# A change to a kernel

A Trainium2 kernel in raw Bass. Each change is traced through the code before it is run; then its result is given, and at the end why.

## The inputs

The reference program's inputs, by name, type and shape:

~~~text
x: int32 [8, 512]
L0_tok_W: float32 [8000, 192]
L0_attn_time_decay: float32 [192]
L0_attn_time_first: float32 [192]
L0_attn_time_mix_k: float32 [1, 1, 192]
L0_attn_time_mix_v: float32 [1, 1, 192]
L0_attn_time_mix_r: float32 [1, 1, 192]
L0_attn_Wk: float32 [192, 192]
L0_attn_Wv: float32 [192, 192]
L0_attn_Wr: float32 [192, 192]
L0_attn_Wo: float32 [192, 192]
L0_ffn_w_router: float32 [4, 192]
L0_ffn_gamma1: float32 [192]
L0_ffn_beta1: float32 [192]
L0_ffn_w1: float32 [1344, 192]
L0_ffn_b1: float32 [1344]
L0_ffn_w2: float32 [384, 960]
L0_ffn_b2: float32 [384]
L1_attn_ln1_w: float32 [192]
L1_attn_ln1_b: float32 [192]
L1_attn_ln2_w: float32 [192]
L1_attn_ln2_b: float32 [192]
L1_attn_in_proj_w: float32 [902, 192]
L1_attn_conv_w: float32 [512, 4]
L1_attn_conv_b: float32 [512]
L1_attn_dt_bias: float32 [6]
L1_attn_A_log: float32 [6]
L1_attn_D_skip: float32 [6]
L1_attn_ssm_norm_w: float32 [384]
L1_attn_out_proj_w: float32 [192, 384]
L1_attn_fc1_w: float32 [768, 192]
L1_attn_fc2_w: float32 [192, 384]
L1_ffn_Wr: float32 [192, 8]
L1_ffn_w1: float32 [8, 192, 768]
L1_ffn_w3: float32 [8, 192, 768]
L1_ffn_w2: float32 [8, 768, 192]
L1_ffn_s1: float32 [192, 768]
L1_ffn_s3: float32 [192, 768]
L1_ffn_s2: float32 [768, 192]
~~~

## The kernel

This version passes the check below. Parts that the changes do not touch are left out, as marked.

~~~python
from contextlib import ExitStack, contextmanager
import concourse.bass as bass
from concourse import mybir
ALU = mybir.AluOpType
ACT = mybir.ActivationFunctionType
F32 = mybir.dt.float32
BF16 = mybir.dt.bfloat16
I32 = mybir.dt.int32
AX_X = mybir.AxisListType.X
P = 128
C = 192
CH = C // 2
B, T = 8, 512
# ... lines 14 to 47 left out
    def sb(name, shape, dt=F32):
        return ctx.enter_context(nc.sbuf_tensor(name, shape, dt))
# ... lines 50 to 54 left out
def bc(ap, n):
    return ap.unsqueeze(len(ap.shape)).broadcast_to([*ap.shape, n])
def setup_constants(kit):
    nc = kit.nc
    sb = tile_maker(nc, kit.ctx)
# ... lines 60 to 76 left out
def ln_stats(dve, src, stats, mv, var_eps, eps):
# ... lines 78 to 83 left out
    return dve.tensor_scalar(var_eps[:, :], mv[:, :, 1], float(eps), None, ALU.add)
# ... lines 85 to 88 left out
        last = dve.tensor_scalar(out[:, j, :], src[:, j, :], mv[:, j, 0:1], rstd[:, j:j + 1],
                                 ALU.subtract, ALU.mult)
    return last
def embed_and_time_mix(kit, a):
    nc = kit.nc
    with kit.phase() as ctx:
        sb, ps = tile_maker(nc, ctx), psum_maker(nc, ctx)
        tokens = sb("tokens", [P, NB], I32)
# ... lines 97 to 99 left out
        row_of = sb("row_of", [P, NB], I32)
        row_now = sb("row_now", [P, U, J], I32)
# ... lines 102 to 139 left out
        counted = (h0_ready, rstd_ready, xn_ready, xT_psum, xT_ready, mixed_ready, proj_psum, proj_read,
# ... lines 141 to 143 left out
        def _(sp):
            for s in counted:
# ... lines 146 to 153 left out
        def _(pool):
            pool.wait_ge(rows_ready, 1)
            with pool.Fori(0, TURNS) as t:
# ... lines 157 to 172 left out
        def _(dve):
# ... lines 174 to 180 left out
            dve.tensor_scalar(tok_tmp[:, :], tok_f[:, :], 0.0, None, ALU.is_ge)
            dve.tensor_scalar(in_vocab[:, :], tok_f[:, :], float(VOCAB), None, ALU.is_lt)
            dve.tensor_scalar(tok_f[:, :], tok_f[:, :], 0.0, float(VOCAB - 1), ALU.max, ALU.min)
# ... lines 184 to 186 left out
            with dve.Fori(0, TURNS) as t:
# ... lines 188 to 210 left out
                for u in range(U):
                    dve.drain()
                    need(dve, proj_read, t, 3 * U, 3 * u + 0)
                    for c in range(2):
                        dve.tensor_tensor_scan(omax[:, c, 1:T + 1], decay[:, c:c + 1].broadcast_to([CH, T]),
# ... lines 216 to 239 left out
                    dve.drain()
                    dve.tensor_tensor(den[:, :, :], ea, qden[:, :, 0:T], ALU.mult)
                    dve.tensor_tensor(num[:, :, :], ea, pnum[:, :, 0:T], ALU.mult)
                    dve.drain()
                    dve.tensor_tensor(den[:, :, :], den[:, :, :], eb, ALU.add)
                    dve.tensor_tensor(num[:, :, :], num[:, :, :], bv[:, :, :], ALU.add)
                    dve.drain()
                    dve.reciprocal(den[:, :, :], den[:, :, :])
                    dve.tensor_tensor(num[:, :, :], num[:, :, :], gate[:, u], ALU.mult)
                    dve.drain()
                    need(dve, out_psum, t, U, u, ago=U)
                    dve.tensor_tensor(z[:, u], num[:, :, :], den[:, :, :], ALU.mult).then_inc(z_ready, 1)
                for u in range(U):
                    need(dve, out_psum, t, U, u)
                    dve.tensor_tensor(kit.h[:, bass.ds(t * (U * J) + u * J, J), :], ps_o[:, :, 0:C], h0[:, u],
                                      ALU.add).then_inc(h_written, 1)
        @block.tensor
        def _(pe):
            pe.wait_ge(loaded, 96)
            with pe.Fori(0, TURNS) as t:
                for u in range(U):
                    need(pe, xn_ready, t, U, u)
                    need(pe, xT_ready, t, U, u, ago=1)
                    for j in range(J):
                        for c in range(2):
                            last = pe.transpose(ps_t[0:CH, c, j * P:(j + 1) * P], xn[:, u, j, c * CH:(c + 1) * CH],
                                                kit.ident[:, :])
                    last.then_inc(xT_psum, 1)
                for u in range(U):
                    need(pe, mixed_ready, t, U, u)
                    for o in range(3):
                        need(pe, proj_read, t, 3 * U, 3 * u + o, ago=2)
                        for m in range(2):
                            for c in range(2):
                                last = pe.matmul(ps_p[0:CH, (u + o) % 2, m, :], wkvr[:, o, c, m * CH:(m + 1) * CH],
                                                 mixed[:, u, o, c, :], start=c == 0, stop=c == 1)
                        last.then_inc(proj_psum, 1)
                for u in range(U):
                    need(pe, z_ready, t, U, u)
                    need(pe, h_written, t, U, u, ago=1)
                    for j in range(J):
                        for c in range(2):
                            last = pe.matmul(ps_o[:, j, 0:C], z[:, u, c, j * P:(j + 1) * P], wo[:, c, :],
                                             start=c == 0, stop=c == 1)
                    last.then_inc(out_psum, 1)
        @block.scalar
        def _(act):
            with act.Fori(0, TURNS) as t:
                for u in range(U):
                    need(act, xT_psum, t, U, u)
                    need(act, mixed_ready, t, U, u, ago=U)
                    act.activation(xT[:, u, :, 1:T + 1], ps_t[0:CH, :, :], ACT.Copy).then_inc(xT_ready, 1)
                for u in range(U):
                    for o in range(3):
                        need(act, proj_psum, t, 3 * U, 3 * u + o)
                        if o == 0:
                            need(act, z_ready, t, U, u, ago=U)
                        act.activation((kT, vT, gate)[o][:, u], ps_p[0:CH, (u + o) % 2, :, :],
                                       ACT.Sigmoid if o == 2 else ACT.Copy).then_inc(proj_read, 1)
                for u in range(U):
                    need(act, gaps_ready, t, U, u)
                    act.activation(gap_lo[:, u], gap_lo[:, u], ACT.Exp)
                    act.activation(gap_hi[:, u], gap_hi[:, u], ACT.Exp, scale=-1.0).then_inc(exps_ready, 1)
EXPERTS0 = 4
# ... lines 304 to 329 stand in the diff
    R = B * EXPERTS0
    with kit.phase() as ctx:
        sb, ps = tile_maker(nc, ctx), psum_maker(nc, ctx)
        stats = sb("b_stats", [P, U, J, 6])
        mv = sb("b_mv", [P, U, J, 2])
        var_eps = sb("b_var_eps", [P, U, J])
        rstd = sb("b_rstd", [P, U, J])
        xn = sb("b_xn", [P, U, J, C])
        xT = sb("b_xT", [CH, U, 2, T])
        w_router = sb("w_router", [CH, 2, EXPERTS0])
        probs = sb("probs", [P, NB, EXPERTS0])
        prob_rows = sb("prob_rows", [P, J, B, EXPERTS0])
        peak = sb("peak", [P, NB])
        mass = sb("mass", [P, NB])
        score = sb("score", [R, T])
        mark = sb("mark", [R, T])
        tie = sb("tie", [R, T])
        tie_rank = sb("tie_rank", [R, T])
# ... lines 348 to 356 stand in the diff
        ps_l = ps("b_ps_l", [P, U, 512])
        ps_s = ps("b_ps_s", [R, J, P])
        ps_b = ps("b_ps_b", [P, 2, J, R])
        (loaded, var_ready, rstd_ready, xn_ready, x1_kept, xT_psum, xT_ready, logit_psum, logit_read, shifted,
         exp_ready, probs_ready, score_psum, taken_ready, taken_psum) = (
            kit.sem("b_" + n) for n in (
                "loaded var_ready rstd_ready xn_ready x1_kept xT_psum xT_ready logit_psum logit_read shifted "
                "exp_ready probs_ready score_psum taken_ready taken_psum").split())
        counted = (var_ready, rstd_ready, xn_ready, x1_kept, xT_psum, xT_ready, logit_psum, logit_read)
        block = ctx.enter_context(nc.Block())
        @block.sync
        def _(sp):
            for s in counted:
                sp.sem_inc(s, U)
            sp.dma_start(w_router[:, :, :], a["w_router"]).then_inc(loaded, 16)
        @block.gpsimd
        def _(pool):
            with pool.Fori(0, TURNS) as t:
                for u in range(U):
                    need(pool, var_ready, t, U, u)
                    ln_rstd(kit, pool, rstd[:, u, :], var_eps[:, u, :]).then_inc(rstd_ready, 1)
                for u in range(U):
                    need(pool, xn_ready, t, U, u)
                    kit.apart(pool)
                    pool.tensor_copy(x1[:, bass.ds(t * (U * J) + u * J, J), :], xn[:, u]).then_inc(x1_kept, 1)
        @block.vector
        def _(dve):
            dve.memset(ones[:, :], 1.0)
            with dve.Fori(0, TURNS) as t:
                for u in range(U):
                    dve.drain()
                    ln_stats(dve, kit.h[:, bass.ds(t * (U * J) + u * J, J), :], stats[:, u], mv[:, u],
                             var_eps[:, u], 1e-5).then_inc(var_ready, 1)
                for u in range(U):
                    need(dve, rstd_ready, t, U, u)
                    need(dve, xT_psum, t, U, u, ago=U)
                    need(dve, x1_kept, t, U, u, ago=U)
                    ln_apply(dve, xn[:, u], kit.h[:, bass.ds(t * (U * J) + u * J, J), :], mv[:, u],
                             rstd[:, u]).then_inc(xn_ready, 1)
                for u in range(U):
                    need(dve, logit_psum, t, U, u)
                    dve.tensor_copy(probs[:, bass.ds(t * (U * J) + u * J, J), :], ps_l[:, u, 0:J * EXPERTS0].rearrange(
                        "p (j e) -> p j e", j=J)).then_inc(logit_read, 1)
            dve.drain()
            dve.tensor_reduce(peak[:, :], probs[:, :, :], AX_X, ALU.max)
            dve.drain()
            dve.tensor_tensor(probs[:, :, :], probs[:, :, :], bc(peak[:, :], EXPERTS0), ALU.subtract).then_inc(shifted, 1)
            dve.wait_ge(exp_ready, 1)
            dve.tensor_reduce(mass[:, :], probs[:, :, :], AX_X, ALU.add)
            dve.drain()
            dve.reciprocal(mass[:, :], mass[:, :])
            dve.drain()
            dve.tensor_tensor(prob_rows[:, :, :, :].rearrange("p j b e -> p b j e"),
                              probs[:, :, :].rearrange("p (b j) e -> p b j e", j=J),
                              bc(mass[:, :].rearrange("p (b j) -> p b j", j=J), EXPERTS0), ALU.mult)\
               .then_inc(probs_ready, 1)
# ... lines 413 to 419 stand in the diff
            dve.drain()
            dve.tensor_scalar(room[:, :], count[:, :], -1.0, float(CAP0), ALU.mult, ALU.add)
            dve.tensor_tensor_scan(tie_rank[:, :], ones[:, :], tie[:, :], 0.0, ALU.mult, ALU.add)
            dve.drain()
            dve.scalar_tensor_tensor(out=tie[:, :], in0=tie_rank[:, :], scalar=room[:, :], in1=tie[:, :],
                                     op0=ALU.is_le, op1=ALU.mult)
            dve.drain()
            dve.tensor_tensor(taken[:, 0, :], mark[:, :], tie[:, :], ALU.add)
            dve.drain()
            dve.tensor_tensor(taken[:, 1, :], taken[:, 0, :], score[:, :], ALU.mult).then_inc(taken_ready, 1)
            dve.wait_ge(taken_psum, 1)
            for e in reversed(range(EXPERTS0)):
                for w in range(2):
                    src = ps_b[:, w, :, :].rearrange("p j (b e) -> p b j e", e=EXPERTS0)[:, :, :, e]
                    dst = bands[:, w, :, e].rearrange("p (b j) -> p b j", j=J)
                    if e == EXPERTS0 - 1:
                        dve.tensor_copy(dst, src)
                    else:
                        dve.tensor_tensor(dst, src, bands[:, w, :, e + 1].rearrange("p (b j) -> p b j", j=J), ALU.add)
                dve.drain()
        @block.tensor
        def _(pe):
            pe.wait_ge(loaded, 16)
            with pe.Fori(0, TURNS) as t:
                for u in range(U):
                    need(pe, xn_ready, t, U, u)
                    need(pe, xT_ready, t, U, u, ago=1)
                    for j in range(J):
                        for c in range(2):
                            last = pe.transpose(ps_t[0:CH, c, j * P:(j + 1) * P], xn[:, u, j, c * CH:(c + 1) * CH],
                                                kit.ident[:, :])
                    last.then_inc(xT_psum, 1)
                for u in range(U):
                    need(pe, xT_ready, t, U, u)
                    need(pe, logit_read, t, U, u, ago=U)
                    for j in range(J):
                        for c in range(2):
                            last = pe.matmul(ps_l[:, u, j * EXPERTS0:(j + 1) * EXPERTS0], xT[:, u, c, j * P:(j + 1) * P],
                                             w_router[:, c, :], start=c == 0, stop=c == 1)
                    last.then_inc(logit_psum, 1)
            pe.wait_ge(probs_ready, 1)
            for j in range(J):
                last = pe.transpose(ps_s[:, j, :], prob_rows[:, j].rearrange("p b e -> p (b e)"), kit.ident[:, :])
            last.then_inc(score_psum, 1)
            pe.wait_ge(taken_ready, 1)
            for w in range(2):
                for j in range(J):
                    last = pe.transpose(ps_b[:, w, j, :], taken[:, w, j * P:(j + 1) * P], kit.ident[0:R, 0:R])
            last.then_inc(taken_psum, 1)
        @block.scalar
        def _(act):
            with act.Fori(0, TURNS) as t:
                for u in range(U):
                    need(act, xT_psum, t, U, u)
                    need(act, logit_psum, t, U, u, ago=U)
                    act.activation(xT[:, u], ps_t[0:CH, :, :], ACT.Copy).then_inc(xT_ready, 1)
            act.wait_ge(shifted, 1)
            act.activation(probs[:, :, :], probs[:, :, :], ACT.Exp).then_inc(exp_ready, 1)
HEADS, HD = 12, C // 12
MLP = 4 * C
FC1_TILES = MLP // P
QSCALE = HD ** -0.5
G3 = HEADS // 4
# ... lines 483 to 531 left out
def moe_attention_ffn(kit, a, x1, bands):
    nc = kit.nc
    with kit.phase() as ctx:
        sb, ps = tile_maker(nc, ctx), psum_maker(nc, ctx)
# ... lines 536 to 586 left out
        def _(sp):
            sp.dma_start(gamma[:, :], a["gamma1"].broadcast_to([P, C])).then_inc(loaded, 16)
            sp.dma_start(beta[:, :], a["beta1"].broadcast_to([P, C])).then_inc(loaded, 16)
            sp.dma_start(b2[:, :, :], a["b2"].broadcast_to([P, 2, C])).then_inc(loaded, 16)
# ... lines 591 to 599 left out
        def _(pool):
            def finish_y(t):
# ... lines 602 to 605 left out
                pool.tensor_tensor(y[:, :, 0:C], y[:, :, 0:C], gamma[:, :].unsqueeze(1).broadcast_to([P, J, C]), ALU.mult)
                pool.drain()
                pool.tensor_tensor(y[:, :, 0:C], y[:, :, 0:C], beta[:, :].unsqueeze(1).broadcast_to([P, J, C]), ALU.add)
# ... lines 609 to 620 left out
            def stack(t):
                for j in range(J):
# ... lines 623 to 630 left out
                    pool.tensor_copy(qs[:, :, 0:3, :], q_part[:, :, 0:1, :].broadcast_to([P, HEADS, 3, HD]))
                    pool.tensor_copy(qs[:, :, 3:5, :], q_part[:, :, 1:2, :].broadcast_to([P, HEADS, 2, HD]))
# ... lines 633 to 649 left out
        def _(dve):
# ... lines 651 to 711 left out
            def o_copy(t, k):
# ... lines 713 to 716 left out
                dve.tensor_tensor(o[:, 2 * k:2 * k + 2, :], bank(key).rearrange("p (m n) -> p m n", m=2)[:, :, 0:C],
                                  b2[:, 0:1, :].broadcast_to([P, 2, C]), ALU.add).then_inc(w_by_dve, 1)
# ... lines 719 to 795 left out
        def _(pe):
# ... lines 797 to 854 left out
            def scores(t, n):
# ... lines 856 to 928 left out
            def turn(t):
                prev, ahead = t > 0, t + 1 < B
                for n in range(NS):
                    scores(t, n)
# ... lines 933 to 1063 left out
NH, HP = 6, DI // 6
# ... lines 1065 to 1076 left out
        last, first = t >= 0, t + 1 < B
# ... lines 1078 to 1097 left out
def state_space_block(kit, a):
    nc = kit.nc
    with kit.phase() as ctx:
        sb, ps = tile_maker(nc, ctx), psum_maker(nc, ctx)
        R = J * NH
# ... lines 1103 to 1118 left out
        pick = sb("pick", [3 * 32, R, P], BF16)
        unpick = sb("unpick", [3 * 32, R, P], BF16)
        pick_half = sb("pick_half", [3 * 32, R, HP], BF16)
# ... lines 1122 to 1152 left out
        seg = sb("seg", [P, R, P])
# ... lines 1154 to 1181 left out
        def count(k, t, i):
# ... lines 1183 to 1186 left out
        def _(sp):
            for dst, src in ((lnw[:, :, :], a["ln12"]), (wz[:, :, :], a["wz"]),
                             (wx[:, :, :], a["wx"]), (conv_w[:, :, :], a["conv_w"]), (conv_b[:, :], a["conv_b"]),
                             (dt_bias[:, :], a["dt_bias"].broadcast_to([P, NH])),
                             (neg_a[:, :], a["a_log"].broadcast_to([P, NH])),
# ... lines 1192 to 1202 left out
        def _(pool):
# ... lines 1204 to 1208 left out
            def make():
# ... lines 1210 to 1215 left out
                pool.affine_select(out=upto[:, :], in_=ones[:, :], compare_op=ALU.is_ge, fill=0.0, base=0,
                                   pattern=[[1, P]], channel_multiplier=-1).then_inc(made, 1)
                pool.affine_select(out=past[:, :], in_=ones[:, :], compare_op=ALU.is_ge, fill=0.0, base=-1,
                                   pattern=[[-1, P]], channel_multiplier=1).then_inc(made, 1)
                pool.affine_select(out=after16[:, :, :], in_=after16[:, :, :], compare_op=ALU.is_ge, fill=LOWEST_LOG,
                                   base=0, pattern=[[0, 4], [1, P]], channel_multiplier=-1).then_inc(made, 1)
                for w in range(3):
                    for n, (dst, one) in enumerate(((pick, 1.0), (unpick, -1.0), (pick_half, 1.0))):
                        if w > 0:
                            pool.wait_ge(made, 9 + 3 * (w - 1) + n)
                        pool.affine_select(out=dst[:, :, :], in_=dst[:, :, :], compare_op=ALU.not_equal, fill=one,
                                           base=32 * w, pattern=[[1, R], [0, dst.shape[2]]], channel_multiplier=-1)\
                            .then_inc(made, 1)
            def turn(t):
# ... lines 1230 to 1237 left out
                if begins:
                    u = t + 1
                    for j in range(J):
                        pool.wait_ge(by_dve["xt"], count("xt", u, j))
# ... lines 1242 to 1248 left out
        def _(dve):
# ... lines 1250 to 1269 left out
            def step_1(t):
                key = ("dt", t, 0)
                dve.wait_ge(w_psum, place[key] + 1)
                dve.tensor_tensor(dt[:, :, :], bank(key)[:, 0:R].rearrange("p (j h) -> p j h", j=J),
                                  dt_bias[:, :].unsqueeze(1).broadcast_to([P, J, NH]), ALU.add).then_inc(by_dve["dt"], 1)
# ... lines 1275 to 1289 left out
            def step_3(t):
# ... lines 1291 to 1300 left out
                dve.tensor_tensor(dt_d[:, :, :], dt[:, :, :], neg_a[:, :].unsqueeze(1).broadcast_to([P, J, NH]), ALU.mult)
                dve.drain()
                dve.tensor_scalar(log_a[:, :, 0:R], dt_d[:, :, :].rearrange("p j h -> p (j h)").unsqueeze(1)
                                  .broadcast_to([P, 3, R]), LOWEST_LOG, None, ALU.max).then_inc(log_ready, 1)
# ... lines 1305 to 1316 left out
            def conv_tile(t, i):
                m = XORDER[i]
                dve.wait_ge(by_act["x"], count("x", t, i))
# ... lines 1320 to 1326 left out
            def times_cb(t, j):
                dve.wait_ge(by_act["cb"], count("cb", t, 0))
                dve.wait_ge(by_act["row"], count("row", t, (NH * j + NH - 1) // 4))
                here = seg[:, NH * j:NH * j + NH, :]
                dve.tensor_tensor(here, here, cb[:, j:j + 1, :].broadcast_to([P, NH, P]), ALU.mult).then_inc(mt_ready, 1)
            def times_c(t, j):
                dve.wait_ge(c_moved, 32 * (t + 1))
                dve.wait_ge(by_act["ec"], count("ec", t, j))
                dve.tensor_tensor(spread_c[:, j], spread_c[:, j], c_twice[:, (j + 1) * P:(j + 2) * P].unsqueeze(1)
                                  .broadcast_to([P, KD, P]), ALU.mult).then_inc(spread_ready, 1)
# ... lines 1337 to 1353 left out
            def gated(t, m):
                if m == 0:
                    dve.wait_ge(y_psum, J * t + J)
                dve.wait_ge(by_act["z"], count("z", t, m))
# ... lines 1358 to 1361 left out
            def mean_square(t):
                dve.wait_ge(by_act["sq"], count("sq", t, J - 1))
# ... lines 1364 to 1384 left out
            def times_gate(t, m):
                key = ("a", t, m)
                dve.wait_ge(w_psum, place[key] + 1)
                dve.wait_ge(by_act["g"], count("g", t, m))
# ... lines 1389 to 1443 left out
            dve.memset(log_a[:, :, R:32], 0.0)
# ... lines 1445 to 1455 left out
        def _(pe):
            def free(key):
                n = place[key]
                if n >= SHARES:
                    k, t, i = order[n - SHARES]
                    for read in (by_act, by_dve):
                        if k in read:
                            pe.wait_ge(read[k], count(k, t, i))
# ... lines 1464 to 1473 left out
            def steps(t):
                key = ("dt", t, 0)
                pe.wait_ge(by_act["y"], count("y", t, 1))
# ... lines 1477 to 1489 left out
            def running_sums(t):
# ... lines 1491 to 1493 left out
                flat = log_a[:, 0, 0:R]
                pe.matmul(bank(key)[:, 0:R], ones[:, :], flat, start=True, stop=True)
                pe.matmul(bank(key)[:, R:2 * R], past[:, :], flat, start=True, stop=True)
# ... lines 1497 to 1509 left out
            def spread_plain(t, n):
                key = ("ec", t, n)
                free(key)
                flat = pick_half[:, :, :].rearrange("p r d -> p (r d)")
                for m in range(KD):
                    r = NH * (n + 1) + 2 * m
                    last = pe.matmul(bank(key)[:, m * P:(m + 1) * P], flat[:, r * HP:(r + 2) * HP], parts[:, :],
# ... lines 1517 to 1542 left out
            def new_state(t, j):
                key = ("new", t, j)
                if j == 0:
                    pe.wait_ge(by_act["bt"], count("bt", t, 0))
# ... lines 1547 to 1554 left out
            def chunk(t, j):
                pe.wait_ge(mt_ready, J * t + j + 1)
                pe.wait_ge(by_dve["xt"], count("xt", t, j))
# ... lines 1558 to 1584 left out
            def output(k, t, half):
                key = (k, t, half)
                src, w = (yy, w_out) if k == "out" else (f, wf2)
                if k == "o":
                    pe.wait_ge(by_dve["a"], count("a", t, KD - 1))
# ... lines 1590 to 1596 left out
            def hidden(k, t, m):
                key = (k, t, m)
                if k == "g" and m == 0:
                    pe.wait_ge(by_act["y2"], count("y2", t, 1))
# ... lines 1601 to 1659 left out
        def _(act):
# ... lines 1661 to 1686 left out
            def squares(t, j):
# ... lines 1688 to 1692 left out
                act.activation(got, got, ACT.Square, accum_out=ms[:, j:j + 1]).then_inc(by_act["sq"], 1)
            def decay(t):
# ... lines 1695 to 1699 left out
                for i in range(2):
                    here = slice(i * DS, (i + 1) * DS)
                    act.activation(whole[here], bank(key)[here, 0:R].rearrange("p (j m i) -> p j m i", j=J, m=KD)[:, :, :, i],
                                   ACT.Exp)
                act.activation(to_end[:, :, :].rearrange("p j h -> p (j h)"), bank(key)[:, R:2 * R], ACT.Exp)\
# ... lines 1705 to 1777 left out
CAP = 1280
SLOTS = E8 * CAP
NOWHERE = float(1 << 20)
LO = P // E8
HALF = P // 2
CW = C + HALF
class SharedExpert:
    def __init__(self, kit, a, x1, ctx, batch0):
        sb, ps = tile_maker(kit.nc, ctx), psum_maker(kit.nc, ctx)
# ... lines 1787 to 1799 left out
        self.counted = (self.x_ready, self.xT_psum, self.xT_ready, self.g_psum, self.g_ready, self.u_psum,
                        self.f_ready, self.o_psum, self.h_done) = [
            kit.sem(n + m) for m in "x_ready xT_psum xT_ready g_psum g_ready u_psum f_ready o_psum h_done".split()]
    def sync(self, sp):
        for x in self.counted:
# ... lines 1805 to 1823 left out
    def tensor(self, pe):
# ... lines 1825 to 1854 left out
        with pe.Fori(1, self.turns) as t:
            turn(t)
        outputs(self.turns - 1, 0)
    def scalar(self, act):
        with act.Fori(0, self.turns) as t:
# ... lines 1860 to 1869 left out
def norm_and_router(kit, a, x1, logits):
    nc = kit.nc
    with kit.phase() as ctx:
        sb, ps = tile_maker(nc, ctx), psum_maker(nc, ctx)
# ... lines 1874 to 1892 left out
        def _(pool):
            with pool.Fori(0, TURNS) as t:
# ... lines 1895 to 1904 left out
        def _(dve):
            with dve.Fori(0, TURNS) as t:
                for u in range(U):
                    dve.drain()
                    ln_stats(dve, kit.h[:, bass.ds(t * (U * J) + u * J, J), :], stats[:, u], mv[:, u],
                             var_eps[:, u], 1e-5).then_inc(s["var_ready"], 1)
                for u in range(U):
                    need(dve, s["rstd_ready"], t, U, u)
                    need(dve, s["xT_psum"], t, U, u, ago=U)
                    need(dve, s["x1_kept"], t, U, u, ago=U)
                    ln_apply(dve, xn[:, u], kit.h[:, bass.ds(t * (U * J) + u * J, J), :], mv[:, u],
                             rstd[:, u]).then_inc(s["xn_ready"], 1)
                for u in range(U):
                    need(dve, s["logit_psum"], t, U, u)
                    dve.tensor_copy(logits[:, bass.ds(t * (U * J) + u * J, J), :],
                                    ps_l[:, u, 0:J * E8].rearrange("p (j e) -> p j e", j=J)).then_inc(s["logit_read"], 1)
        @block.tensor
        def _(pe):
            pe.wait_ge(loaded, 16)
            with pe.Fori(0, TURNS) as t:
                for u in range(U):
                    need(pe, s["xn_ready"], t, U, u)
                    need(pe, s["xT_ready"], t, U, u, ago=U)
                    for j in range(J):
                        for c in range(2):
                            last = pe.transpose(ps_t[0:CH, u, c, j * P:(j + 1) * P], xn[:, u, j, c * CH:(c + 1) * CH],
                                                kit.ident[:, :])
                    last.then_inc(s["xT_psum"], 1)
                for u in range(U):
                    need(pe, s["xT_ready"], t, U, u)
                    need(pe, s["logit_read"], t, U, u, ago=U)
                    for j in range(J):
                        for c in range(2):
                            last = pe.matmul(ps_l[:, u, j * E8:(j + 1) * E8], xT[:, u, c, j * P:(j + 1) * P],
                                             wr[:, c, :], start=c == 0, stop=c == 1)
                    last.then_inc(s["logit_psum"], 1)
        @block.scalar
        def _(act):
            with act.Fori(0, TURNS) as t:
                for u in range(U):
                    need(act, s["xT_psum"], t, U, u)
                    need(act, s["logit_psum"], t, U, u, ago=U)
                    act.activation(xT[:, u], ps_t[0:CH, u, :, :], ACT.Copy).then_inc(s["xT_ready"], 1)
def choose_slots(kit, logits, weight, slot):
    nc = kit.nc
    with kit.phase() as ctx:
        sb, ps = tile_maker(nc, ctx), psum_maker(nc, ctx)
        V = [P, NB, E8]
        probs, probs2, mark8, rank8 = sb("r_probs", V), sb("r_probs2", V), sb("r_mark8", V), sb("r_rank8", V)
        hot = [sb("r_hot0", V), sb("r_hot1", V)]
        score = sb("r_score", V)
        order = sb("order", [P, E8])
        peak = sb("r_peak", [P, 2, NB])
        mass = sb("r_mass", [P, NB])
        slot_f = sb("slot_f", [P, 2, NB])
        rows = sb("r_rows", [P, 2, P])
        mark = sb("r_mark", [P, 2, P])
        tie = sb("r_tie", [P, 2, P])
        rank = sb("r_rank", [P, 2, P])
        ones = sb("r_ones", [P, P])
        same = sb("same", [P, P])
        before = sb("before", [P, P])
        hotT = sb("hotT", [E8, P])
        first_i = sb("first_i", [E8, 1], I32)
# ... lines 1969 to 1977 stand in the diff
        ps_c = ps("r_ps_c", [P, 512])
        ps_r = ps("r_ps_r", [P, 2, P])
        ps_k = ps("r_ps_k", [P, 512])
        made, made_f, same_psum, same_ready, before_ready, shifted, exp_ready = kit.sems(
            "r_made r_made_f r_same_psum r_same_ready r_before_ready r_shifted r_exp_ready")
        score_ready, rows_psum, counted, total_ready, more_counted, more_total, slots_ready, slots_psum = kit.sems(
            "r_score_ready r_rows_psum r_counted r_total_ready r_more_counted r_more_total r_slots_ready r_slots_psum")
        block = ctx.enter_context(nc.Block())
        @block.gpsimd
        def _(pool):
            for e in range(E8):
                pool.memset(order[:, e:e + 1], float(E8 - e))
            pool.memset(ones[:, :], 1.0)
            pool.memset(hotT[:, :], 0.0).then_inc(made, 1)
            pool.wait_ge(made, 1)
            pool.affine_select(out=hotT[:, :].rearrange("e (b f) -> e b f", f=E8),
                               in_=hotT[:, :].rearrange("e (b f) -> e b f", f=E8), compare_op=ALU.not_equal,
                               fill=1.0, base=0, pattern=[[0, LO], [-1, E8]], channel_multiplier=1)
            pool.iota(first_i[:, :], pattern=[[0, 1]], base=-1, channel_multiplier=CAP).then_inc(made, 1)
            pool.wait_ge(same_ready, 1)
            pool.affine_select(out=before[:, :], in_=same[:, :], compare_op=ALU.is_gt, fill=0.0, base=0,
                               pattern=[[1, P]], channel_multiplier=-1).then_inc(before_ready, 1)
        @block.vector
# ... lines 2001 to 2006 stand in the diff
            dve.tensor_reduce(peak[:, 0, :], logits[:, :, :], AX_X, ALU.max)
            dve.drain()
            dve.tensor_tensor(probs[:, :, :], logits[:, :, :], bc(peak[:, 0, :], E8), ALU.subtract).then_inc(shifted, 1)
            dve.wait_ge(exp_ready, 1)
            dve.tensor_reduce(mass[:, :], probs[:, :, :], AX_X, ALU.add)
            dve.drain()
            dve.reciprocal(mass[:, :], mass[:, :])
            dve.drain()
            dve.tensor_tensor(probs[:, :, :], probs[:, :, :], bc(mass[:, :], E8), ALU.mult)
            dve.drain()
            for k, p in enumerate((probs, probs2)):
                dve.tensor_reduce(peak[:, k, :], p[:, :, :], AX_X, ALU.max)
                dve.drain()
                dve.tensor_tensor(mark8[:, :, :], p[:, :, :], bc(peak[:, k, :], E8), ALU.is_equal)
                dve.drain()
                dve.tensor_tensor(mark8[:, :, :], mark8[:, :, :], order[:, :].unsqueeze(1).broadcast_to(V), ALU.mult)
                dve.drain()
                dve.tensor_reduce(mass[:, :], mark8[:, :, :], AX_X, ALU.max)
                dve.drain()
                dve.tensor_tensor(hot[k][:, :, :], mark8[:, :, :], bc(mass[:, :], E8), ALU.is_equal)
                dve.drain()
                if k == 0:
                    dve.scalar_tensor_tensor(out=probs2[:, :, :], in0=hot[0][:, :, :], scalar=-4.0, in1=probs[:, :, :],
                                             op0=ALU.mult, op1=ALU.add)
                    dve.drain()
            dve.tensor_tensor(mass[:, :], peak[:, 0, :], peak[:, 1, :], ALU.add)
            dve.drain()
            dve.tensor_scalar(mass[:, :], mass[:, :], 1e-9, None, ALU.max)
            dve.drain()
            dve.reciprocal(mass[:, :], mass[:, :])
            dve.drain()
            dve.tensor_tensor(weight[:, :, :], peak[:, :, :], mass[:, :].unsqueeze(1).broadcast_to([P, 2, NB]), ALU.mult)
            dve.drain()
            dve.tensor_tensor(score[:, :, :], hot[0][:, :, :], bc(weight[:, 0, :], E8), ALU.mult)
            dve.tensor_tensor(mark8[:, :, :], hot[1][:, :, :], bc(weight[:, 1, :], E8), ALU.mult)
            dve.tensor_tensor(rank8[:, :, :], hot[0][:, :, :], hot[1][:, :, :], ALU.add)
            dve.drain()
            dve.tensor_tensor(score[:, :, :], score[:, :, :], mark8[:, :, :], ALU.add)
            dve.drain()
            dve.scalar_tensor_tensor(out=score[:, :, :], in0=rank8[:, :, :], scalar=-1.0, in1=score[:, :, :],
                                     op0=ALU.add, op1=ALU.add).then_inc(score_ready, 1)
# ... lines 2048 to 2060 stand in the diff
            dve.tensor_scalar(tie[:, :, :], rows[:, :, :], kth, None, ALU.is_equal)
            dve.wait_ge(more_total, 1)
            dve.tensor_scalar(room[:, :], ps_k[:, 1:2], -1.0, float(CAP), ALU.mult, ALU.add)
            def ranks(src, n):
                dve.drain()
                for hi in range(2):
                    last = dve.tensor_tensor_scan(rank[:, hi, :], ones[:, :], src[:, hi, :], 0.0, ALU.mult, ALU.add)
                last.then_inc(more_counted, 1)
                dve.wait_ge(more_total, n)
                dve.tensor_copy(offset[:, :], ps_k[:, 2:4])
                dve.drain()
                for hi in range(2):
                    dve.tensor_scalar(rank[:, hi, :], rank[:, hi, :], offset[:, hi:hi + 1], None, ALU.add)
                dve.drain()
            ranks(tie, 2)
            dve.scalar_tensor_tensor(out=tie[:, :, :], in0=rank[:, :, :], scalar=room[:, :], in1=tie[:, :, :],
                                     op0=ALU.is_le, op1=ALU.mult)
            dve.drain()
            dve.tensor_tensor(mark[:, :, :], mark[:, :, :], tie[:, :, :], ALU.add)
            ranks(mark, 3)
            dve.tensor_scalar(rank[:, :, :], rank[:, :, :], first_slot[:, :], -NOWHERE, ALU.add, ALU.add)
            dve.drain()
            dve.tensor_tensor(rank[:, :, :], rank[:, :, :], mark[:, :, :], ALU.mult)
            dve.drain()
            dve.tensor_scalar(rank[:, :, :], rank[:, :, :], NOWHERE, None, ALU.add).then_inc(slots_ready, 1)
            dve.wait_ge(slots_psum, 1)
            dve.tensor_copy(rank8[:, :, :], ps_r[:, :, :].rearrange("p a (b e) -> p (a b) e", e=E8))
            dve.drain()
            for k in range(2):
                dve.tensor_tensor(mark8[:, :, :], hot[k][:, :, :], rank8[:, :, :], ALU.mult)
                dve.drain()
                dve.tensor_reduce(slot_f[:, k, :], mark8[:, :, :], AX_X, ALU.add)
                dve.drain()
            dve.tensor_copy(slot[:, :, :], slot_f[:, :, :])
            dve.scalar_tensor_tensor(out=weight[:, :, :], in0=slot_f[:, :, :], scalar=float(SLOTS), in1=weight[:, :, :],
                                     op0=ALU.is_lt, op1=ALU.mult)
        @block.tensor
        def _(pe):
            pe.wait_ge(made_f, 1)
            pe.matmul(ps_c[:, 0:P], hotT[:, :], hotT[:, :], start=True, stop=True)
            pe.matmul(ps_c[:, P:P + 1], hotT[:, :], first_f[:, :], start=True, stop=True).then_inc(same_psum, 1)
            pe.wait_ge(score_ready, 1)
            for hi in range(2):
                last = pe.transpose(ps_r[:, hi, :], score[:, hi * LO:(hi + 1) * LO, :].rearrange("p b e -> p (b e)"),
# ... lines 2105 to 2113 stand in the diff
                pe.wait_ge(more_counted, n)
                pe.matmul(ps_k[:, 2:3], before[:, :], rank[:, 0, P - 1:P], start=True, stop=True)
                pe.matmul(ps_k[:, 3:4], before[:, :], rank[:, 1, P - 1:P], start=True, stop=False)
                pe.matmul(ps_k[:, 3:4], same[:, :], rank[:, 0, P - 1:P], start=False, stop=True)\
                  .then_inc(more_total, 1)
            pe.wait_ge(slots_ready, 1)
            for hi in range(2):
                last = pe.transpose(ps_r[:, hi, :], rank[:, hi, :], kit.ident[:, :])
            last.then_inc(slots_psum, 1)
        @block.scalar
        def _(act):
            act.wait_ge(shifted, 1)
            act.activation(probs[:, :, :], probs[:, :, :], ACT.Exp).then_inc(exp_ready, 1)
def deal_out(kit, a, x1, slot, dealt):
    nc = kit.nc
    ZC = SLOTS // E8 * CW // P
    with kit.phase() as ctx:
        sb = tile_maker(nc, ctx)
        zeros = sb("zeros", [P, ZC])
        rows = sb("s_rows", [P, U, J, CW])
        where = sb("s_where", [P, U, 2, J], I32)
        zeroed, cleared, rows_ready, where_ready = kit.sems("s_zeroed s_cleared s_rows_ready s_where_ready")
        scattered = [kit.pool_dma_sem(f"s_scattered{u}") for u in range(U)]
        shared = SharedExpert(kit, a, x1, ctx, 0)
        block = ctx.enter_context(nc.Block())
        @block.sync
        def _(sp):
            shared.sync(sp)
            sp.wait_ge(zeroed, 1)
            for e in range(E8):
                sp.dma_start(dealt[e * CAP:(e + 1) * CAP, :].rearrange("(p r) c -> p (r c)", p=P), zeros[:, :])\
                  .then_inc(cleared, 16)
        @block.vector
        def _(dve):
            dve.memset(zeros[:, :], 0.0).then_inc(zeroed, 1)
            shared.vector(dve, 0, first=True)
            with dve.Fori(1, TURNS) as t:
                shared.vector(dve, t)
            shared.vector_end(dve)
        @block.tensor
        def _(pe):
            shared.tensor(pe)
        @block.scalar
        def _(act):
            shared.scalar(act)
        @block.gpsimd
        def _(pool):
            pool.wait_ge(cleared, 16 * E8)
            with pool.Fori(0, TURNS) as t:
                for u in range(U):
                    pool.tensor_copy(where[:, u], slot[:, :, bass.ds(t * (U * J) + u * J, J)]).then_inc(where_ready, 1)
                    pool.tensor_copy(rows[:, u], x1[:, bass.ds(t * (U * J) + u * J, J), :]).then_inc(rows_ready, 1)
                for u in range(U):
                    pool.wait_ge(where_ready, t * U + (u + 1))
                    pool.wait_ge(rows_ready, t * U + (u + 1))
                    kit.apart(pool)
                    for k in range(2):
                        for j in range(J):
                            pool.indirect_dma_start(
                                out=dealt, out_offset=bass.IndirectOffsetOnAxis(ap=where[:, u, k, j:j + 1], axis=0),
                                in_=rows[:, u, j, :], in_offset=None, bounds_check=SLOTS - 1, oob_is_err=False
                            ).then_inc(scattered[u], 16)
                for u in range(U):
                    pool.wait_ge(scattered[u], t * (2 * J * 16) + 2 * J * 16)
# ... lines 2178 to 2180 left out
CHUNKS = CAP // (CB * P)
CT = CB * P
def routed_experts(kit, a, dealt, done):
    nc = kit.nc
    NC = U * CHUNKS
    with kit.phase() as ctx:
        sb, ps = tile_maker(nc, ctx), psum_maker(nc, ctx)
# ... lines 2188 to 2206 left out
        def _(sp):
# ... lines 2208 to 2212 left out
            def turn(t, last=False):
                for n in range(NC):
# ... lines 2215 to 2219 left out
                    sp.dma_start(x[:, n % 2], dealt[bass.ds((t * U + u) * CAP + k * CT, CT), :].rearrange(
                        "(b p) c -> p b c", p=P)).then_inc(x_in[n % 2], 16)
            load_expert(0, 0)
            with sp.Fori(0, TURNS - 1) as t:
# ... lines 2224 to 2226 left out
        def _(pool):
            with pool.Fori(0, TURNS) as t:
                for n in range(NC):
                    u, k = n // CHUNKS, n % CHUNKS
                    need(pool, s["o_ready"], t, NC, n)
                    pool.dma_start(done[bass.ds((t * U + u) * CAP + k * CT, CT), :].rearrange("(b p) c -> p b c", p=P),
# ... lines 2233 to 2238 left out
        def _(pe):
# ... lines 2240 to 2291 left out
            with pe.Fori(1, TURNS - 1) as t:
# ... lines 2293 to 2296 left out
        def _(act):
# ... lines 2298 to 2313 left out
            with act.Fori(0, TURNS - 1) as t:
# ... lines 2315 to 2317 left out
        def _(dve):
# ... lines 2319 to 2337 left out
            with dve.Fori(1, TURNS) as t:
                turn(t)
            o_copy(TURNS - 1, NC - 1)
def gather_and_store(kit, a, x1, weight, slot, done, out):
    nc = kit.nc
    with kit.phase() as ctx:
        sb = tile_maker(nc, ctx)
        where = sb("g_where", [P, U, 2, J], I32)
# ... lines 2346 to 2353 left out
        def _(pool):
            with pool.Fori(0, TURNS) as t:
# ... lines 2356 to 2370 left out
        def _(dve):
# ... lines 2372 to 2384 left out
            with dve.Fori(1, TURNS) as t:
# ... lines 2386 to 2396 left out
        def _(sp):
# ... lines 2398 to 2400 left out
            with sp.Fori(0, TURNS) as t:
# ... lines 2402 to 2415 left out
def lm_tower(nc, a, out):
    with ExitStack() as ctx:
# ... lines 2418 to 2429 left out
        if PHASES > 3:
# ... lines 2431 to 2434 left out
            slot = sb("slot", [P, 2, NB], I32)
# ... lines 2436 to 2445 left out
def lay_out(i):
# ... lines 2447 to 2449 left out
    def rows(w):
# ... lines 2451 to 2457 left out
    w1[0:CH] = rows(np.asarray(i["L0_ffn_w1"]).T)
# ... lines 2459 to 2461 left out
    return {
# ... lines 2463 to 2467 left out
        "wkvr": np.stack([rows(np.asarray(i[f"L0_attn_W{n}"]).T) for n in "kvr"], axis=1),
        "wo": rows(np.asarray(i["L0_attn_Wo"]).T),
        "w_router": rows(np.asarray(i["L0_ffn_w_router"]).T),
# ... lines 2471 to 2477 left out
        "wz": rows(np.concatenate([in_proj[:, 0:DI], in_proj[:, DI + 4 * P:]], axis=1)),
        "wx": rows(in_proj[:, DI:DI + 4 * P]),
# ... lines 2480 to 2486 left out
        "wf1": rows(np.asarray(i["L1_attn_fc1_w"]).T),
        "wr": rows(np.asarray(i["L1_ffn_Wr"])),
# ... lines 2489 to 2506 left out
~~~

## The check

Each version is built for the chip and then run in the instruction-level simulator with its race detector on. The run must end, and the outputs must be finite and agree with the reference within bounds. A version can fail by a data race, a semaphore race, a deadlock, NaN or inf, wrong values, a read of memory that it has not written, or a refusal by the build. The simulator fills memory that was never written with NaN and refuses most reads of bytes that still belong to an earlier tile. The race detector takes semaphore waits and drains, with what follows from them, as order. Queue order serves between TensorE's matmuls and transposes, except in the row-tile case below; on another engine it does not order a compute instruction's write after an earlier compute instruction's read, whatever the distance. It also counts as data races, when nothing orders them, two engines on one PSUM bank and 32-partition quadrant, reads included; two matmuls from different row tiles of one tiling mode into one bank and quadrant; and two Pool instructions in which different Q7 cores both read or both write the same 16 partitions, the cores being counted from each operand's start partition. A wait on an engine's compute instruction covers its earlier compute instructions. Most reads of SBUF or PSUM bytes last written under another tensor's name are refused, padding included.

## Change 1, to the kernel above

~~~diff
--- before.py
+++ after.py
@@ -304,26 +304,17 @@
 CAP0 = T // 2
 BANDS = ((0, 24), (24, 48), (48, 96), (96, 192))
 TOP_BIT = 29
-def kth_largest(dve, rows, scores, bits, cand, bit, count, keep, mark, k, total=None):
-    dve.memset(bits[:, :], 0)
-    dve.memset(bit[:, :], 1 << TOP_BIT)
+QUARTS = (TOP_BIT + 1) // 2
+def kth_largest(dve, scores, cand, drop, count, mark, k):
+    dve.memset(cand[:, :], 1 << TOP_BIT)
     dve.drain()
-    with dve.Fori(0, TOP_BIT + 1) as step:
-        dve.tensor_tensor(cand[:, :], bits[:, :], bit[:, :], ALU.bitwise_or)
+    for b in range(TOP_BIT, -1, -1):
+        dve.tensor_scalar(mark, scores, cand[:, :].bitcast(F32), 0.0, ALU.is_ge, ALU.add, accum_out=count[:, :])
         dve.drain()
-        last = dve.tensor_scalar(mark, scores, cand[:, :].bitcast(F32), 0.0, ALU.is_ge, ALU.add,
-                                 accum_out=count[:, :])
-        if total is None:
-            dve.drain()
-            counted = count
-        else:
-            counted = total(dve, step, last)
-        dve.tensor_scalar(keep[:, :], counted[:, :], float(k), None, ALU.is_ge)
+        dve.tensor_scalar(drop[:, :], count[:, :], float(k), float(1 << b), ALU.is_lt, ALU.mult)
         dve.drain()
-        dve.tensor_tensor(keep[:, :], keep[:, :], bit[:, :], ALU.mult)
-        dve.tensor_scalar(bit[:, :], bit[:, :], 1, None, ALU.logical_shift_right)
-        dve.drain()
-        dve.tensor_tensor(bits[:, :], bits[:, :], keep[:, :], ALU.bitwise_or)
+        dve.scalar_tensor_tensor(out=cand[:, :], in0=cand[:, :], scalar=(1 << b) >> 1, in1=drop[:, :],
+                                 op0=ALU.bitwise_or, op1=ALU.bitwise_xor)
         dve.drain()
 def route_tokens(kit, a, x1, bands):
     nc = kit.nc
@@ -348,9 +339,7 @@
         taken = sb("taken", [R, 2, T])
         ones = sb("b_ones", [R, T])
         bits = sb("bits", [R, 1], I32)
-        cand = sb("cand", [R, 1], I32)
-        bit = sb("bit", [R, 1], I32)
-        keep = sb("keep", [R, 1], I32)
+        drop = sb("drop", [R, 1], I32)
         count = sb("count", [R, 1])
         room = sb("room", [R, 1])
         ps_t = ps("b_ps_t", [P, 2, T])
@@ -413,7 +402,7 @@
             dve.wait_ge(score_psum, 1)
             dve.tensor_copy(score[:, :], ps_s[:, :, :])
             dve.drain()
-            kth_largest(dve, R, score[:, :], bits, cand, bit, count, keep, mark[:, :], CAP0)
+            kth_largest(dve, score[:, :], bits, drop, count, mark[:, :], CAP0)
             kth = bits[:, :].bitcast(F32)
             dve.tensor_scalar(mark[:, :], score[:, :], kth, 0.0, ALU.is_gt, ALU.add, accum_out=count[:, :])
             dve.tensor_scalar(tie[:, :], score[:, :], kth, None, ALU.is_equal)
@@ -1969,9 +1958,14 @@
         first_f = sb("first_f", [E8, 1])
         first_slot = sb("first_slot", [P, 1])
         bits = sb("r_bits", [P, 1], I32)
-        cand = sb("r_cand", [P, 1], I32)
-        bit = sb("r_bit", [P, 1], I32)
-        keep = sb("r_keep", [P, 1], I32)
+        cand = sb("r_cand", [P, 3], I32)
+        next3 = sb("r_next3", [P, 3], I32)
+        three = sb("r_three", [P, QUARTS, 3], I32)
+        add = sb("r_add", [P, 1], I32)
+        above = sb("r_above", [P, 1])
+        reach = sb("r_reach", [P, 3])
+        mark3 = sb("r_mark3", [P, 3, 2 * P])
+        count3 = sb("r_count3", [P, 3])
         count = sb("r_count", [P, 1])
         room = sb("r_room", [P, 1])
         offset = sb("r_offset", [P, 2])
@@ -2001,6 +1995,9 @@
         def _(dve):
             dve.wait_ge(made, 2)
             dve.tensor_copy(first_f[:, :], first_i[:, :]).then_inc(made_f, 1)
+            for q in range(QUARTS):
+                for n in range(3):
+                    dve.memset(three[:, q, n:n + 1], (n + 1) << (TOP_BIT - 1 - 2 * q))
             dve.wait_ge(same_psum, 1)
             dve.tensor_copy(same[:, :], ps_c[:, 0:P])
             dve.tensor_copy(first_slot[:, :], ps_c[:, P:P + 1]).then_inc(same_ready, 1)
@@ -2048,13 +2045,28 @@
             dve.wait_ge(rows_psum, 1)
             dve.tensor_copy(rows[:, :, :], ps_r[:, :, :])
             dve.drain()
-            def total(dve, step, last):
-                last.then_inc(counted, 1)
-                dve.wait_ge(total_ready, step + 1)
-                return ps_k[:, 0:1]
             flat = rows[:, :, :].rearrange("p a b -> p (a b)")
             mark_flat = mark[:, :, :].rearrange("p a b -> p (a b)")
-            kth_largest(dve, P, flat, bits, cand, bit, count, keep, mark_flat, CAP, total)
+            dve.memset(bits[:, :], 0)
+            dve.tensor_copy(cand[:, :], three[:, 0, :])
+            dve.drain()
+            for q in range(QUARTS):
+                for n in range(3):
+                    last = dve.tensor_scalar(mark3[:, n, :], flat, cand[:, n:n + 1].bitcast(F32), 0.0, ALU.is_ge, ALU.add,
+                                             accum_out=count3[:, n:n + 1])
+                last.then_inc(counted, 1)
+                if q + 1 < QUARTS:
+                    dve.tensor_tensor(next3[:, :], three[:, q + 1, :], bits[:, :].broadcast_to([P, 3]), ALU.bitwise_or)
+                dve.wait_ge(total_ready, q + 1)
+                dve.tensor_scalar(reach[:, :], ps_k[:, 4:7], float(CAP), 0.0, ALU.is_ge, ALU.add,
+                                  accum_out=above[:, :])
+                dve.drain()
+                dve.tensor_scalar(add[:, :], above[:, :], float(1 << (TOP_BIT - 1 - 2 * q)), None, ALU.mult)
+                dve.drain()
+                if q + 1 < QUARTS:
+                    dve.tensor_tensor(cand[:, :], next3[:, :], add[:, :].broadcast_to([P, 3]), ALU.bitwise_or)
+                dve.tensor_tensor(bits[:, :], bits[:, :], add[:, :], ALU.bitwise_or)
+                dve.drain()
             kth = bits[:, :].bitcast(F32)
             dve.tensor_scalar(mark_flat, flat, kth, 0.0, ALU.is_gt, ALU.add, accum_out=count[:, :])\
                .then_inc(more_counted, 1)
@@ -2105,9 +2117,9 @@
                                     kit.ident[:, :])
             last.then_inc(rows_psum, 1)
             pe.wait_ge(before_ready, 1)
-            with pe.Fori(0, TOP_BIT + 1) as step:
-                pe.wait_ge(counted, step + 1)
-                pe.matmul(ps_k[:, 0:1], same[:, :], count[:, :], start=True, stop=True).then_inc(total_ready, 1)
+            for q in range(QUARTS):
+                pe.wait_ge(counted, q + 1)
+                pe.matmul(ps_k[:, 4:7], same[:, :], count3[:, :], start=True, stop=True).then_inc(total_ready, 1)
             pe.wait_ge(more_counted, 1)
             pe.matmul(ps_k[:, 1:2], same[:, :], count[:, :], start=True, stop=True).then_inc(more_total, 1)
             for n in (2, 3):
~~~

### Trace

1. The hunks in order:
   - `kth_largest` loses its `Fori`, `bits`/`bit`/`keep` and the `total` hook. It becomes a 30-trip Python loop over `cand`, `drop`, `count`, `mark`.
   - `route_tokens` drops `cand`, `bit`, `keep` and adds `drop` `[R,1]` I32. The call passes `bits` as `cand`.
   - `choose_slots` gets `cand` `[P,3]`, `next3`, `three` `[P,15,3]`, `add`, `above`, `reach`, `mark3`, `count3`.
   - The DVE block adds 45 memsets of `three`.
   - The search becomes 15 trips of three candidates each, reading `ps_k[:, 4:7]`, with `counted` and `total_ready`.
   - The PE block does 15 matmuls of `count3` into `ps_k[:, 4:7]`.

2. Does the binary search in `kth_largest` compute the same bits? Trip b=29: `cand` = 0x20000000, and `mark` counts scores at or above it. With count < 256, `drop` = 1.0 * 2^29, written as int32. Then `cand = (cand | 1<<28) ^ drop` = 0x10000000. With count >= 256, `drop` = 0 and `cand` = 0x30000000. Trip b=15: bit 15 is the trial, bit 14 is set next, and bit 15 is cleared if too few scores reach it. Trip b=0: `(1 << 0) >> 1` = 0, so only bit 0 may be cleared. The final value is the greatest pattern whose count is at least k, as before. Scores lie in [0, 1], and 1.0 is 0x3f800000, which fits in 30 bits.

3. Are the numbers exact? `drop` passes through the fp32 ALU. A power of two up to 2^29 is exact in fp32 and in int32. The bitwise instruction has int32 `in0`, `in1` and `out`. The Trainium skill's page on DVE scalar operands says that in bit-vector mode streams pass raw and an immediate is a raw 32-bit pattern. So the int `(1 << b) >> 1` serves if the builder encodes it as an integer. `tensor_scalar(bit, bit, 1, None, logical_shift_right)` in the passing version carried an int immediate through a bit operation. The same treatment in `scalar_tensor_tensor` is not printed, so a small doubt about encoding or acceptance stays.

4. Same-engine order in `kth_largest`: memset `cand`, drain; `mark` and `count`, drain; `drop`, drain; `cand` in place, drain. Each read of `count`, `drop` and `cand` has a drain after its writer. The next write of `count` or `mark` follows three drains. `score` is copied and drained before the call. After b=0 a drain precedes the reading of `kth`. `cand` used in place has equal input and output patterns. No gap is left.

5. Who writes the buffers first? `bits` in `route_tokens` is written by the memset through its new role as `cand`. `drop` is written before `scalar_tensor_tensor` reads it. `cand`, `bit` and `keep` have no other printed use in that function. All operands start at partition 0, so no quadrant mismatch arises.

6. The table `three`: QUARTS = 30 // 2 = 15. q=0 shifts by 28: 0x10000000, 0x20000000, 0x30000000. q=7 shifts by 14: 1, 2, 3 times 2^14. q=14 shifts by 0: 1, 2, 3. Each has at most two significant bits, exact whichever way memset converts. The memsets touch disjoint words. The first read, `tensor_copy(cand, three[:, 0, :])`, comes after many drains in the softmax and top-2 code.

7. The 2-bit search at q=0: `bits` = 0 and `cand` = {1,2,3}<<28. `count3[:, n]` gets each count over 256 elements. PE sums by expert with `same`, a matrix the passing version also used for one column. `reach` is three comparisons with 1280, and `above` adds them under ADD to 0..3. Counts fall as the candidate rises, so `above` is exactly the two-bit digit. `add = above * 2^28` is at most 3<<28, exact in int32. `bits |= add`, and `cand = three[1] | old bits | add`. At q=7 `next3` holds old bits with {1,2,3}<<12, and `add` supplies digit 7 at shift 14. At q=14 no next candidate is built and `bits` receives its last two bits. The result is again the greatest qualifying pattern. Negative scores of -1 never reach a positive candidate.

8. DVE hazards in that loop: `next3` reads `bits`, and `bits` is rewritten two drains later. `cand` is rewritten after those drains too, past the three reads. The `cand` and `bits` writes both read `add`, which a drain precedes. Could the next trip's `next3` write meet the previous read of `next3`? The drain closing the trip orders them. `mark3` and `count3` slots are disjoint within a trip and separated by drains between trips. Before the loop, memset `bits` and the copy to `cand` are followed by a drain.

9. Cross-engine handshake: trip 0 increments `counted` to 1 on the n=2 instruction, and that wait covers n=0 and n=1. PE writes `ps_k[:, 4:7]` and makes `total_ready` 1, then DVE waits for 1. Trip 7: 8 and 8. Trip 14: 15 and 15. DVE overwrites `count3` only after PE has finished reading it. PE overwrites `ps_k` at trip q+1 only after DVE instructions that follow a drain past the `reach` read. No single wait can be met by another increment, since DVE and PE alternate, and neither semaphore has another printed waiter.

10. PSUM: could the `start=True` matmul into columns 4:7 harm columns 1..3? Those are written later: column 1 after `more_counted`, columns 2 and 3 later still. The PSUM page says `first_mm` clears bits, not data. The PE write of column 1 waits for a DVE instruction issued after the final drain, so the last `reach` read is complete. No two engines share the bank unordered. `reach` takes one PSUM input, which VectorE may do.

11. After the loop, `mark_flat` and `count` are written by the `is_gt` instruction before any reader. `more_counted` and `more_total` keep their values 1, 2, 3. Per-slice `bitcast(F32)` keeps 4-byte elements and a `[P, 1]` scalar. `above` and `count3` are fp32 accumulators, so no integer accumulation is met. New space is about 3.3 KiB per partition, chiefly `mark3` at 3072 bytes.

12. Weighing: arithmetic, drains and semaphores all close. The riskiest new access is PE's repeated write of `ps_k[:, 4:7]`, closed by `pe.wait_ge(counted, q + 1)` on instructions after the drained `reach` read. The remaining doubt is the integer immediate in the bitwise `scalar_tensor_tensor`, which would show as wrong values or a refusal. A pass is forecast.

Verdict before the run: it passes the check (chance of passing: 80 in 100).

### Result

The version passed the check. It also gave the right result on a Trainium2 chip.

## Why change 1 passed

A near version failed with a data race:

~~~text
RaceCondition: Single-core race (core 0)
WRITE(r_mark) without proper synchronization with prior op WRITE(r_mark) which is DVE instruction #2476, but this WRITE is only synchronized with DVE instructions through #2475.
Prior Instruction I-14377 : DVE TensorScalarPtr out=[dt.float32@r_mark_set:[[256, 128], [1, 256]], dt.float32@r_count3_set:[[3, 128], [1, 1]]] in=[dt.float32@r_rows_set:[[256, 128], [1, 256]], dt.float32@r_cand_set:[[3, 128], [1, 1]], 0] op0=AluOpType.is_ge reverse0=False op1=AluOpType.add reverse1=False apply_transpose=False is_tensor_scalar_addr=False is_scalar_tensor_tensor=False is_tensor_tensor_scan=False negate_second_output=False 
[cut]
~~~

From that version to this one:

~~~diff
--- before.py
+++ after.py
@@ -1965,4 +1965,5 @@
         above = sb("r_above", [P, 1])
         reach = sb("r_reach", [P, 3])
+        mark3 = sb("r_mark3", [P, 3, 2 * P])
         count3 = sb("r_count3", [P, 3])
         count = sb("r_count", [P, 1])
@@ -2052,5 +2053,5 @@
             for q in range(QUARTS):
                 for n in range(3):
-                    last = dve.tensor_scalar(mark_flat, flat, cand[:, n:n + 1].bitcast(F32), 0.0, ALU.is_ge, ALU.add,
+                    last = dve.tensor_scalar(mark3[:, n, :], flat, cand[:, n:n + 1].bitcast(F32), 0.0, ALU.is_ge, ALU.add,
                                              accum_out=count3[:, n:n + 1])
                 last.then_inc(counted, 1)
~~~

The change puts three candidate comparisons back to back on VectorE with no drain between them: `for n in range(3): last = dve.tensor_scalar(mark3[:, n, :], ...)`. The comparison output is never used, since only `accum_out=count3[:, n:n + 1]` matters, but each instruction still writes it. Here `mark3 = sb("r_mark3", [P, 3, 2 * P])` gives each n its own 256 columns, and `count3` gives each its own column. The same slot is rewritten only in the next trip, after the drains of the trip before it.

The near version sent all three outputs to `mark_flat`. Its message reports a WRITE of `r_mark` against a prior WRITE of `r_mark`, DVE #2476, with the later one synchronized only through #2475. The prior instruction is the `is_ge` comparison with `r_count3` as accumulator. The pair is likely n=0 and n=1 of one trip; the message names no n. The deciding rule comes from the message: adjacent writes of the same bytes on the DVE queue need a drain or a wait.

The remaining risks also close. `pe.wait_ge(counted, q + 1)` and `dve.wait_ge(total_ready, q + 1)` alternate over `count3` and `ps_k[:, 4:7]`. The digit arithmetic yields the same greatest qualifying pattern.

The trace in hindsight. The forecast was right. Step 8 decided it with "`mark3` and `count3` slots are disjoint within a trip", though step 12 ranked PE's `ps_k[:, 4:7]` write as riskier than this write pair. Step 11 gives the new space as "about 3.3 KiB". The declared tensors of `choose_slots` grow by 8+12+180+4+4+12+3072+12 bytes less 8 for `bit` and `keep`, which is 3296 bytes, or 3.2 KiB, before any padding; the verdict does not change. The result settles the doubt of steps 3 and 12: the build accepts the integer immediate in the bitwise `scalar_tensor_tensor`, and the outputs are right in the simulator and on the chip.

To carry over. When a loop is widened so that several VectorE instructions run without a drain between them, check every output for overlap, including a discarded elementwise result beside an `accum_out`.
